# LayerNorm reciprocals on the vector engine split into quarters, moved into attention's gaps and rescheduled across engines

A Trainium2 kernel in raw Bass, reviewed for correctness before it was run.

## The reference

~~~python
import numpy as np
import jax
import jax.numpy as jnp
def _softmax(x, axis=-1):
    return jax.nn.softmax(x, axis=axis)
def _gelu(x):
    return jax.nn.gelu(x, approximate=True)
def _silu(x):
    return jax.nn.silu(x)
def _sigmoid(x):
    return jax.nn.sigmoid(x)
def _layernorm(x, axis=-1, eps=1e-05):
    m = jnp.mean(x, axis=axis, keepdims=True)
    v = jnp.var(x, axis=axis, keepdims=True)
    return (x - m) / jnp.sqrt(v + eps)
def _scatter_add(tgt, idx, src, axis=0):
    return tgt.at[idx].add(src)
def _segment_sum(src, seg, n):
    return jax.ops.segment_sum(src, seg, n)
kernel_name = 'mk_macaron_d1_jaxref_r4_3b79d4'
def setup_inputs(seed: int=0):
    np.random.seed(seed)
    _w = jnp.asarray
    def _L0_attn_setup():
        import jax, jax.numpy as jnp
        import numpy as np
        from jax import lax
        B, T, HID, NH = (4, 512, 256, 16)
        D = HID // NH
        LN_EPS = 1e-05
        NORM_EPS = 1e-06
        key = jax.random.key(seed)
        ks = jax.random.split(key, 3)
        s = 0.02
        return {'x': jax.random.normal(ks[0], (B, T, HID), jnp.float32), 'ln_g': jnp.ones((HID,), jnp.float32), 'ln_b': jnp.zeros((HID,), jnp.float32), 'w_qkvb': jax.random.normal(ks[1], (HID, 4 * HID), jnp.float32) * s, 'b_qkvb': jnp.zeros((4 * HID,), jnp.float32), 'w_out': jax.random.normal(ks[2], (HID, HID), jnp.float32) * s, 'b_out': jnp.zeros((HID,), jnp.float32)}
    _L0_attn_in = _L0_attn_setup()
    def _L0_ffn_setup():
        import jax, jax.numpy as jnp
        import numpy as np
        D_IN, D_HID = (256, 1024)
        def _ternary(key, shape):
            return jax.random.randint(key, shape, -1, 2).astype(jnp.float32)
        def _tlin(x, w, s):
            return jnp.einsum('bsi,oi->bso', x, w) * s
        key = jax.random.key(seed)
        ks = jax.random.split(key, 12)
        inv = lambda fan: 1.0 / np.sqrt(fan).astype(np.float32)
        return {'x': jax.random.normal(ks[0], (4, 512, D_IN), dtype=jnp.float32), 'w1_w': _ternary(ks[1], (D_HID, D_IN)), 'w1_s': jax.random.uniform(ks[2], (D_HID,), dtype=jnp.float32) * inv(D_IN), 'w2_w': _ternary(ks[3], (D_HID, D_IN)), 'w2_s': jax.random.uniform(ks[4], (D_HID,), dtype=jnp.float32) * inv(D_IN), 'h1_w': _ternary(ks[5], (D_HID, D_HID)), 'h1_s': jax.random.uniform(ks[6], (D_HID,), dtype=jnp.float32) * inv(D_HID), 'h2_w': _ternary(ks[7], (D_HID, D_HID)), 'h2_s': jax.random.uniform(ks[8], (D_HID,), dtype=jnp.float32) * inv(D_HID), 'w3_w': _ternary(ks[9], (D_IN, D_HID)), 'w3_s': jax.random.uniform(ks[10], (D_IN,), dtype=jnp.float32) * inv(D_HID)}
    _L0_ffn_in = _L0_ffn_setup()
    _d = {'L0_attn_x': _L0_attn_in['x'], 'L0_attn_ln_g': _L0_attn_in['ln_g'], 'L0_attn_ln_b': _L0_attn_in['ln_b'], 'L0_attn_w_qkvb': _L0_attn_in['w_qkvb'], 'L0_attn_b_qkvb': _L0_attn_in['b_qkvb'], 'L0_attn_w_out': _L0_attn_in['w_out'], 'L0_attn_b_out': _L0_attn_in['b_out'], 'L0_ffn_w1_w': _L0_ffn_in['w1_w'], 'L0_ffn_w1_s': _L0_ffn_in['w1_s'], 'L0_ffn_w2_w': _L0_ffn_in['w2_w'], 'L0_ffn_w2_s': _L0_ffn_in['w2_s'], 'L0_ffn_h1_w': _L0_ffn_in['h1_w'], 'L0_ffn_h1_s': _L0_ffn_in['h1_s'], 'L0_ffn_h2_w': _L0_ffn_in['h2_w'], 'L0_ffn_h2_s': _L0_ffn_in['h2_s'], 'L0_ffn_w3_w': _L0_ffn_in['w3_w'], 'L0_ffn_w3_s': _L0_ffn_in['w3_s']}
    _x0 = _d['L0_attn_x']
    _d['L0_attn_x'] = jax.random.normal(jax.random.fold_in(jax.random.key(seed), 1), (4, 1024, 256), dtype=_x0.dtype)
    del _x0
    return _d
def reference(L0_attn_x, L0_attn_ln_g, L0_attn_ln_b, L0_attn_w_qkvb, L0_attn_b_qkvb, L0_attn_w_out, L0_attn_b_out, L0_ffn_w1_w, L0_ffn_w1_s, L0_ffn_w2_w, L0_ffn_w2_s, L0_ffn_h1_w, L0_ffn_h1_s, L0_ffn_h2_w, L0_ffn_h2_s, L0_ffn_w3_w, L0_ffn_w3_s):
    def _L0_attn_ref(x, ln_g, ln_b, w_qkvb, b_qkvb, w_out, b_out):
        import jax, jax.numpy as jnp
        import numpy as np
        from jax import lax
        B, T, HID, NH = (4, 512, 256, 16)
        D = HID // NH
        LN_EPS = 1e-05
        NORM_EPS = 1e-06
        b, t = x.shape[:2]
        mu = jnp.mean(x, axis=-1, keepdims=True)
        var = jnp.mean((x - mu) ** 2, axis=-1, keepdims=True)
        normed = (x - mu) * lax.rsqrt(var + LN_EPS) * ln_g + ln_b
        proj = normed @ w_qkvb + b_qkvb
        q, k, v, beta_pre = jnp.split(proj, 4, axis=-1)
        beta = jax.nn.sigmoid(beta_pre)
        def heads(a):
            return a.reshape(b, t, NH, D).transpose(1, 0, 2, 3)
        q, k, v, beta = (heads(q), heads(k), heads(v), heads(beta))
        k = k / jnp.maximum(jnp.linalg.norm(k, axis=-1, keepdims=True), NORM_EPS)
        S0 = jnp.zeros((b, NH, D, D), x.dtype)
        def step(S, inp):
            q_t, k_t, v_t, beta_t = inp
            retrieval = jnp.einsum('bhij,bhj->bhi', S, k_t)
            S = S + jnp.einsum('bhi,bhj->bhij', beta_t * (v_t - retrieval), k_t)
            o_t = jnp.einsum('bhij,bhj->bhi', S, q_t)
            return (S, o_t)
        _, out_t = lax.scan(step, S0, (q, k, v, beta))
        scan_out = out_t.transpose(1, 0, 2, 3).reshape(b, t, NH * D)
        return x + scan_out @ w_out + b_out
    def _L0_ffn_ref(x, w1_w, w1_s, w2_w, w2_s, h1_w, h1_s, h2_w, h2_s, w3_w, w3_s):
        import jax, jax.numpy as jnp
        import numpy as np
        D_IN, D_HID = (256, 1024)
        def _ternary(key, shape):
            return jax.random.randint(key, shape, -1, 2).astype(jnp.float32)
        def _tlin(x, w, s):
            return jnp.einsum('bsi,oi->bso', x, w) * s
        h = jax.nn.silu(_tlin(x, w1_w, w1_s)) * _tlin(x, w2_w, w2_s)
        h = jax.nn.gelu(_tlin(h, h1_w, h1_s), approximate=False)
        h = jax.nn.gelu(_tlin(h, h2_w, h2_s), approximate=False)
        return _tlin(h, w3_w, w3_s)
    x = L0_attn_x
    x = x + 0.5 * _L0_ffn_ref(_layernorm(x, axis=-1), L0_ffn_w1_w, L0_ffn_w1_s, L0_ffn_w2_w, L0_ffn_w2_s, L0_ffn_h1_w, L0_ffn_h1_s, L0_ffn_h2_w, L0_ffn_h2_s, L0_ffn_w3_w, L0_ffn_w3_s)
    x = x + _L0_attn_ref(_layernorm(x, axis=-1), L0_attn_ln_g, L0_attn_ln_b, L0_attn_w_qkvb, L0_attn_b_qkvb, L0_attn_w_out, L0_attn_b_out)
    x = x + 0.5 * _L0_ffn_ref(_layernorm(x, axis=-1), L0_ffn_w1_w, L0_ffn_w1_s, L0_ffn_w2_w, L0_ffn_w2_s, L0_ffn_h1_w, L0_ffn_h1_s, L0_ffn_h2_w, L0_ffn_h2_s, L0_ffn_w3_w, L0_ffn_w3_s)
    return x
_drawn_inputs = setup_inputs
def setup_inputs(seed=0):
    import zlib
    import numpy as np
    out = dict(_drawn_inputs(seed))
    spreads = {'L0_attn_ln_g': (1.0, 0.2),
     'L0_attn_ln_b': (0.0, 0.1),
     'L0_attn_b_qkvb': (0.0, 0.1),
     'L0_attn_b_out': (0.0, 0.1)}
    factors = {}
    for name, (base, spread) in spreads.items():
        noise = np.random.default_rng([zlib.crc32(name.encode()), seed]).standard_normal(out[name].shape)
        drawn = base * np.exp(spread * noise) if base else spread * noise
        out[name] = jnp.asarray(drawn.astype(out[name].dtype))
    for name, factor in factors.items():
        out[name] = (out[name] * factor).astype(out[name].dtype)
    return out
~~~

## The kernel before

This version passed the check below.

Parts that the change does not touch are left out, as marked.

~~~python
from contextlib import ExitStack
import concourse.bass as bass
from concourse import mybir
F32 = mybir.dt.float32
F16 = mybir.dt.float16
ALU = mybir.AluOpType
ACT = mybir.ActivationFunctionType
AX = mybir.AxisListType
P = 128
B, T, HID = 4, 1024, 256
NH, D = 16, 16
FF = 1024
LN_EPS = 1e-5
NORM_EPS = 1e-6
KT_IN = HID // P
KT_FF = FF // P
SLAB_T = 128
SLABS = T // SLAB_T
N = B * SLAB_T
C = 16
CH = SLAB_T // C
HP = P // D
QUADS = P // 32
GB = KT_IN * B
GP = GB // 2
ITEMS = GP * CH
RUNS = 2 * ITEMS
COLS = KT_IN * N
HALVES = 2
HCH = CH // HALVES
HRUNS = RUNS // HALVES
RING = 4
PAR = {}
for _name, _n in (("w1_s", KT_FF), ("w2_s", KT_FF), ("h1_s", KT_FF), ("h2_s", KT_FF), ("w3_s", KT_IN),
                  ("ln_g", KT_IN), ("ln_b", KT_IN), ("b_qkvb", 4 * KT_IN), ("b_out", KT_IN)):
    PAR[_name] = (sum(n for _, n in PAR.values()), _n)
NPAR = sum(n for _, n in PAR.values())
W_AT = {}
for _name, _n in (("w1", KT_IN * FF), ("w2", KT_IN * FF), ("h1", KT_FF * FF), ("h2", KT_FF * FF), ("w3", KT_FF * HID)):
    W_AT[_name] = (sum(n for _, n in W_AT.values()), _n)
W_COLS = sum(n for _, n in W_AT.values())
W_PIECE = 2048
W_PIECES = W_COLS // W_PIECE
W_STAGES = 3
W_DONE = {name: -(-(at + n) // W_PIECE) for name, (at, n) in W_AT.items()}
KK = [(t, t) for t in range(1, C)]
QK = [(t, t + 1) for t in range(C)]
KK_AT = [HRUNS * t * (t - 1) // 2 for t in range(C + 1)]
DOTS = HALVES * (len(KK) + len(QK))
DOT_KK = [h * len(KK) for h in range(HALVES)]
DOT_QK = [HALVES * len(KK) + h * len(QK) for h in range(HALVES)]
PAIR_BUFFERS = 4
L1, L2, L3, LO = 0, 2 * KT_FF, 2 * KT_FF + 4 * KT_FF, 2 * KT_FF + 8 * KT_FF
SLOTS = LO + KT_FF
FFN_BANKS = 4
FFN_S, FFN_V = 4 * KT_FF, KT_IN
FFN_U = FFN_S + FFN_V
UNITS = 3 * KT_FF
ATT_BANKS = 2
PROJ = [2, 3, 0, 1, 6, 7, 4, 5]
ATT_USES = "SSSS" + "VV" + "SSSS" + "V" * DOTS + "VV"
U_PROJ = [0, 1, 2, 3, 6, 7, 8, 9]
U_NORM = 4
U_DOTS = 10
U_OUT = U_DOTS + DOTS
ATT_U = len(ATT_USES)
AV, AS = ATT_USES.count("V"), ATT_USES.count("S")
STEP_KNORM = 1
CHUNK_STEPS = 2 + 2 * (C - 1) + 1
ATT_STEPS = STEP_KNORM + CH * CHUNK_STEPS + 1
TICKS = 2 * SLOTS
ACT_LAG, POOL_LAG = 1, 2
E_PROJ = [19, 20, 21, 22, 25, 26, 27, 28]
E_NORM = 24
E_RETR = [33] + [54 + 14 * c for c in range(CH - 1)]
E_STATE = [E_RETR[0] + 19] + [e + 12 for e in E_RETR[1:]]
E_OUT = 170
LN_ATT = dict(sum=0, mean=3, square=5, sq_sum=7, var=9, root=14, apply=16, y_root=22, low=26)
LN_B = dict(sum=30, mean=32, square=36, sq_sum=37, var=40, root=54, apply=68, y_root=69, low=70)
LN_NEXT = dict(sum=108, mean=110, square=122, sq_sum=123, var=126, root=135, apply=149, y_root=150, low=152)
LN_LAST = dict(sum=18, mean=19, square=20, sq_sum=21, var=22, root=24, apply=30, low=30)
LN_SECOND = dict(sum=46, mean=48, square=50, sq_sum=51, var=54, root=60, apply=70, low=80)
BESIDE_B, BESIDE_NEXT = (None, 0, 1), (5, 6, 7)
BOTH, ONE_FIRST, ONE_LAST = (TICKS, 1, 1), (SLOTS, 24, 19), (SLOTS, 1, 31)
def ticks_of(slot, kind):
    slots, head_slots, head_ticks = kind
    def upto(x):
        if x <= head_slots:
            return x * head_ticks // head_slots
        return head_ticks + (x - head_slots) * (TICKS - head_ticks) // (slots - head_slots)
    return range(upto(slot), upto(slot + 1))
def is_zero(v):
    return isinstance(v, int) and v == 0
def reads(who, j):
    return ATT_USES[:j + 1].count(who)
def dots_beside(c):
    if 1 <= c < HCH:
        return range(DOT_KK[1] + 5 * (c - 1), DOT_KK[1] + 5 * c)
    if c >= HCH:
        return range(DOT_QK[0] + 4 * (c - HCH), DOT_QK[0] + 4 * (c - HCH) + 4)
    return range(0)
OUT_STEP = 11
TAKE_STEPS = range(5, C, 2)
PAIR_LEAD = 4
DOT_TICK = {DOT_KK[0] + i: E_RETR[0] + 3 + i for i in range(len(KK))}
for _c in range(CH):
    DOT_TICK.update({q: E_RETR[_c] + 3 + 3 * i // 2 for i, q in enumerate(dots_beside(_c))})
DOT_TICK.update({DOT_QK[1] + i: E_STATE[-1] + 2 + i for i in range(len(QK))})
def dots_at(tick):
    return [q for q, e in DOT_TICK.items() if e == tick]
# ... lines 111 to 116 left out
def build(nc, x, w, wqkvb, wout, par, out):
    with ExitStack() as ctx:
        def sb(name, shape, dt=F32):
            return ctx.enter_context(nc.sbuf_tensor(name, shape, dt))
        def bank(name):
            return ctx.enter_context(nc.psum_tensor(name, [P, 512], F32))
        def sem(name):
            return ctx.enter_context(nc.semaphore(name))
# ... lines 125 to 135 left out
        X = sb("X", [P, RING, KT_IN, N])
        xc = sb("xc", [P, KT_IN, N])
        xn = sb("xn", [P, KT_IN, N])
        feature_sum = sb("feature_sum", [P, N])
        roots = sb("roots", [P, 2, N])
        xn_hi = sb("xn_hi", [P, KT_IN, N], F16)
        xn_lo = sb("xn_lo", [P, KT_IN, N], F16)
# ... lines 143 to 146 left out
        KQ = sb("KQ", [P, 2, COLS])
        V = sb("V", [P, COLS])
        beta = sb("beta", [P, COLS])
        U = sb("U", [P, COLS])
        O = sb("O", [P, COLS])
# ... lines 152 to 154 left out
        NK = sb("NK", [P, HALVES, KK_AT[C]])
# ... lines 156 to 166 left out
        ffn_bank = [bank(f"ffn_bank{i}") for i in range(FFN_BANKS)]
        ln_bank = bank("ln_bank")
        att_bank = [bank(f"att_bank{i}") for i in range(ATT_BANKS)]
        state_bank = bank("state_bank")
# ... lines 171 to 174 left out
        masks_step, masks_ready, side_ready, consts_ready, state_zeroed, w_ready = (sem(n) for n in (
            "masks_step", "masks_ready", "side_ready", "consts_ready", "state_zeroed", "w_ready"))
        ln_summed, ln_filled, ln_read, ln_squared, ln_sq_summed, ln_inverted, ln_rooted, ln_normed = (sem(n) for n in (
            "ln_summed", "ln_filled", "ln_read", "ln_squared", "ln_sq_summed", "ln_inverted", "ln_rooted", "ln_normed"))
        ln_hi, ln_lo = sem("ln_hi"), sem("ln_lo")
        ffn_filled, ffn_read, ffn_added = sem("ffn_filled"), sem("ffn_read"), sem("ffn_added")
        hid_mixed, hid_hi_ready, hid_lo_ready = sem("hid_mixed"), sem("hid_hi_ready"), sem("hid_lo_ready")
        att_filled, att_read_v, att_read_s = sem("att_filled"), sem("att_read_v"), sem("att_read_s")
        att_offset, att_normed, k_rooted, y_inverted, y_rooted = (sem(n) for n in (
            "att_offset", "att_normed", "k_rooted", "y_inverted", "y_rooted"))
        y_scaled, y_added, k_ready, k_turned, pairs_ready, kz_ready = (sem(n) for n in (
            "y_scaled", "y_added", "k_ready", "k_turned", "pairs_ready", "kz_ready"))
# ... lines 187 to 192 left out
        def weight(name, k, m):
            at, n = W_AT[name]
            width = HID if name == "w3" else FF
            a = at + k * width + m * P
            return w_sb[:, a:a + P]
# ... lines 198 to 201 left out
        def half(ap, h):
            return ap.rearrange("p (g h r t) -> p g h r t", h=HALVES, r=2 * HCH, t=C)[:, :, h, :, :]
        def at_chunk(ap, c):
            return ap.rearrange("p (g c b t) -> p g c b t", c=CH, b=2, t=C)[:, :, c, :, :]
        def packed(ap, n):
            return ap.rearrange("p (g r w) -> p g r w", g=GP, w=n)
        def nk_row(t, c):
            row = NK[:, c // HCH, KK_AT[t]:KK_AT[t + 1]]
            return row.rearrange("p (g c b t) -> p g c b t", c=HCH, b=2, t=t)[:, :, c % HCH, :, :]
        def four(ap):
            return ap.rearrange("p (g b) t -> p g b t", b=2)
# ... lines 213 to 218 left out
        FIRST, SECOND = (0, 0, 0), (1, 2, 1)
# ... lines 220 to 222 left out
        def run(eng, alone, iteration):
            second = (1, 1, "ffn1", 1, 0)
            alone(FIRST, (0, 0, "ffn1", 0, 0), second)
            iteration(0, ONE_FIRST, SECOND, None, (2, 0, "att", None, 0), None, (3, 2, "ffn1", 2, 1))
            with eng.Fori(1, SLABS - 2) as s:
                a, b = calls_of(s)
                iteration(s, BOTH, a, b, (s * 3 + 1, s, "att", None, s),
                          (s * 3 + 2, s - 1, "ffn2", b[0], s + 1), (s * 3 + 3, s + 2, "ffn1", s * 2 + 2, s + 1))
            s = SLABS - 2
            a, b = calls_of(s)
            iteration(s, BOTH, a, b, (s * 3 + 1, s, "att", None, s), (s * 3 + 2, s - 1, "ffn2", b[0], s + 1),
                      (s * 3 + 3, s + 1, "att", None, s + 1))
            iteration(s + 1, ONE_LAST, None, LAST2, None, (s * 3 + 4, s, "ffn2", LAST2[0], s + 2), None)
            alone(LAST, (s * 3 + 5, s + 1, "ffn2", LAST[0], s + 2), None)
        def in_order(s, kind, a, b, jobs, attention, ln, ffn, lag=0):
            calls = [c for c in (a, b) if c]
            for slot in range(kind[0]):
                for tick in ticks_of(slot, kind):
                    for job, at in zip(jobs, (LN_ATT, LN_B if a else LN_LAST, LN_NEXT)):
                        if job:
                            for part in [p for p, e in at.items() if e == tick]:
                                ln(part, job)
                    attention(s, tick)
                k = slot - lag
                if k >= 0:
                    ffn(calls[k // SLOTS], k % SLOTS)
        def by_itself(call, job, second, ln, ffn, lag=0):
            for part in LN_SECOND:
                ln(part, job)
            for k in range(SLOTS):
                if second:
                    for part in [p for p, e in LN_SECOND.items() if e == k]:
                        ln(part, second)
                if k >= lag:
                    ffn(call, k - lag)
        @block.sync
        def _(sp):
# ... lines 260 to 287 left out
            for s in range(SLABS - RING, SLABS):
                sp.wait_ge(ffn_added, ((2 * s + 3 if s < SLABS - 2 else SLABS + s) + 1) * FFN_V)
                store(s, s % RING)
            sp.wait_ge(stored, 16 * SLABS)
        @block.gpsimd
        def _(pool):
# ... lines 294 to 304 left out
            pool.wait_ge(side_ready, 3)
            def ln(part, job):
                i, s, kind, n, _ = job
                if part == "sum":
# ... lines 309 to 312 left out
                    else:
                        pool.wait_ge(ffn_added, FFN_V if is_zero(s) else (2 * SLABS - 3) * FFN_V if isinstance(s, int) and s == SLABS - 1
                                     else s * (2 * FFN_V) + 0)
                    if not is_zero(i):
                        pool.wait_ge(ln_read, i * 2)
                    pool.tensor_tensor(feature_sum[:, :].unsqueeze(1), slab(s)[:, 0:1, :], slab(s)[:, 1:2, :], ALU.add).then_inc(ln_summed, 1)
                if part == "sq_sum":
                    pool.wait_ge(ln_squared, i * 1 + 1)
                    sq = xn if kind == "att" else gate
                    pool.tensor_tensor(feature_sum[:, :], sq[:, 0, :], sq[:, 1, :], ALU.add).then_inc(ln_sq_summed, 1)
                if part == "low" and kind != "att":
                    pool.wait_ge(ln_hi, n * 1 + 1)
                    pool.tensor_tensor(xn_lo[:, :, :], xn[:, :, :], xn_hi[:, :, :], ALU.subtract).then_inc(ln_lo, 1)
                if part == "low" and kind == "att":
                    pool.wait_ge(y_rooted, s * 1 + 1)
                    pool.tensor_tensor(xc[:, :, :], xc[:, :, :], both(roots[:, 0, :]), ALU.mult).then_inc(y_scaled, 1)
                    pool.wait_ge(y_scaled, s * 1 + 1)
                    resid = slab(s + RING)
                    pool.tensor_tensor(resid, resid, xc[:, :, :], ALU.add).then_inc(y_added, 1)
            def low(n, u):
                layer, m = divmod(u, KT_FF)
                pool.wait_ge(hid_hi_ready, n * UNITS + (u + 1))
                pool.tensor_tensor(hid_lo[layer % 2][:, m, :], hid[:, u % 3, :], hid_hi[layer % 2][:, m, :],
                                   ALU.subtract).then_inc(hid_lo_ready, 1)
            def ffn(call, k):
                n, _, _ = call
                if k < L2 and k % 2:
                    m = k // 2
                    pool.wait_ge(ffn_read, n * FFN_S + (2 * m + 2))
                    pool.tensor_tensor(hid[:, m % 3, :], hid[:, m % 3, :], gate[:, m % 2, :], ALU.mult).then_inc(hid_mixed, 1)
                    if m >= 1:
                        low(n, m - 1)
                elif k == L2:
                    low(n, KT_FF - 1)
                elif L2 <= k < LO and k % 8 == 7:
                    u = KT_FF + (k - L2) // 8 * 2
                    low(n, u)
                    low(n, u + 1)
            def make_pairs(s, q):
                of_q, h, t, w = dot(q)
                if q == 0:
                    pool.wait_ge(k_ready, s * KT_IN + KT_IN)
                if q >= PAIR_BUFFERS:
                    pool.wait_ge(att_filled, s * ATT_U + (U_DOTS + q - PAIR_BUFFERS + 1))
                later = half(KQ[:, 1 if of_q else 0, :], h)[:, :, :, t:t + 1].to_broadcast([P, GP, 2 * HCH, w])
                pool.tensor_tensor(packed(pair(pairs, q), w), later, half(KQ[:, 0, :], h)[:, :, :, 0:w], ALU.mult).then_inc(pairs_ready, 1)
            def make_kz(s, c):
# ... lines 360 to 366 left out
            def attention(s, e):
                for q in dots_at(e + PAIR_LEAD):
                    make_pairs(s, q)
                for c in range(CH):
                    if e == E_RETR[c] + 3:
                        if c == 0:
                            pool.wait_ge(k_turned, s * 1 + 1)
                        make_kz(s, c)
            def alone(call, job, second):
                by_itself(call, job, second, ln, ffn, POOL_LAG)
            def iteration(s, kind, a, b, *jobs):
                in_order(s, kind, a, b, jobs, attention, ln, ffn, POOL_LAG)
            run(pool, alone, iteration)
        @block.scalar
        def _(act):
            act.wait_ge(par_loaded, 16)
            act.mul(w3_half[:, :], par_sb[:, PAR["w3_s"][0]:PAR["w3_s"][0] + KT_IN], 0.5).then_inc(consts_ready, 1)
            act.mul(ln_gain[:, :], par_sb[:, PAR["ln_g"][0]:PAR["ln_g"][0] + KT_IN],
                    (1.0 + LN_EPS) ** -0.5).then_inc(consts_ready, 1)
            act.wait_ge(consts_ready, 2)
            def ln(part, job):
                i, s, kind, _, _ = job
                if part == "square":
                    act.wait_ge(ln_read, i * 2 + 1)
                    sq = xn if kind == "att" else gate
                    act.activation(sq[:, :, :], xc[:, :, :], ACT.Square).then_inc(ln_squared, 1)
                if part == "root":
                    act.wait_ge(ln_inverted, i * 1 + 1)
                    r = roots[:, 1 if kind == "att" else 0, :]
                    act.activation(r, r, ACT.Sqrt).then_inc(ln_rooted, 1)
                if part == "y_root" and kind == "att":
                    act.wait_ge(y_inverted, s * 1 + 1)
                    act.activation(roots[:, 0, :], roots[:, 0, :], ACT.Sqrt).then_inc(y_rooted, 1)
                if part == "apply":
                    act.wait_ge(ln_normed, i * 1 + 1)
                    if kind == "att":
                        for k in range(KT_IN):
                            act.activation(xn[:, k, :], xn[:, k, :], ACT.Identity, scale=ln_gain[:, k:k + 1],
                                           bias=p("ln_b", k)).then_inc(att_normed, 1)
                    else:
                        act.copy(xn_hi[:, :, :], xn[:, :, :]).then_inc(ln_hi, 1)
            def high(n, u):
# ... lines 409 to 411 left out
                act.copy(hid_hi[layer % 2][:, m, :], hid[:, u % 3, :]).then_inc(hid_hi_ready, 1)
            def ffn(call, k):
                n, off, _ = call
                if k < L2:
                    m = k // 2
                    act.wait_ge(ffn_filled, n * FFN_U + (k + 1))
                    if k % 2 == 0:
                        if m >= 2:
                            act.wait_ge(hid_mixed, n * KT_FF + (m - 1))
                        act.activation(gate[:, m % 2, :], ffn_ps(off, k), ACT.Silu, scale=p("w1_s", m)).then_inc(ffn_read, 1)
                    else:
                        if m >= 3:
                            act.wait_ge(hid_lo_ready, n * UNITS + (m - 2))
# ... lines 425 to 427 left out
                elif k == L2:
                    high(n, KT_FF - 1)
                elif L2 <= k < LO and k % 8 == 7:
                    u = KT_FF + (k - L2) // 8 * 2
                    for i in range(2):
# ... lines 433 to 441 left out
            def project(s, i):
# ... lines 443 to 448 left out
                if which == 1:
                    act.activation(k_sq[:, cols], ps, ACT.Square, bias=p("b_qkvb", j))
                act.activation(dest, ps, ACT.Sigmoid if which == 3 else ACT.Identity, bias=p("b_qkvb", j)).then_inc(att_read_s, 1)
            def attention(s, e):
                for i in range(len(PROJ)):
# ... lines 454 to 458 left out
                for c in range(CH):
                    if e == E_RETR[c] + 5:
                        act.wait_ge(resid_ready, s * CH + (c + 1))
                        act.copy(at_chunk(O[:, :], c), four(retr_ps.rearrange("p (g w) -> p g w", w=2 * C)[:, :, C:2 * C])).then_inc(q_saved, 1)
            def alone(call, job, second):
                by_itself(call, job, second, ln, ffn, ACT_LAG)
            def iteration(s, kind, a, b, *jobs):
                in_order(s, kind, a, b, jobs, attention, ln, ffn, ACT_LAG)
            run(act, alone, iteration)
        @block.vector
        def _(dve):
            dve.wait_ge(masks_ready, 2)
            of_head = head_ones[:, :].rearrange("p (q b w) -> p q b w", b=2, w=D)[:, :, :, 0]
            nc.vector.tensor_reduce(quad_ones[:, :], of_head, AX.X, ALU.add).then_inc(side_ready, 1)
            nc.vector.tensor_reduce(side_ones[:, :], of_head.rearrange("p q b -> p b q"), AX.X, ALU.add).then_inc(side_ready, 1)
            nc.vector.tensor_scalar(head_minus[:, :], head_ones[:, :], -1.0, None, ALU.mult).then_inc(side_ready, 1)
            dve.wait_ge(consts_ready, 2)
            dve.wait_ge(state_zeroed, 1)
            dve.wait_ge(side_ready, 3)
            def convert(i):
                a = i % W_STAGES * W_PIECE
                dve.wait_ge(w_staged, 16 * (i + 1))
                nc.vector.tensor_copy(w_sb[:, i * W_PIECE:(i + 1) * W_PIECE], stage[:, a:a + W_PIECE]).then_inc(w_ready, 1)
            def ln_center(job):
                i, s, _, _, ys = job
                if not is_zero(ys):
                    dve.wait_ge(y_added, ys * 1)
                dve.wait_ge(ln_filled, i * 2 + 1)
                nc.vector.tensor_tensor(xc[:, :, :], slab(s), both(ln_bank[:, :]), ALU.subtract).then_inc(ln_read, 1)
            def ln_invert(job):
                i, s, kind, _, _ = job
                dve.wait_ge(ln_filled, i * 2 + 2)
                r = roots[:, 0, :]
                if kind == "att":
                    r = roots[:, 1, :]
                    nc.vector.tensor_scalar(r, ln_bank[:, :], LN_EPS * LN_EPS / (1 + LN_EPS), None, ALU.add).then_inc(att_offset, 1)
                nc.vector.tensor_scalar(roots[:, 0, :], ln_bank[:, :], LN_EPS, None, ALU.add).then_inc(ln_read, 1)
                if kind == "att":
                    dve.wait_ge(att_offset, s * 1 + 1)
                else:
                    dve.wait_ge(ln_read, i * 2 + 2)
                nc.vector.reciprocal(r, r).then_inc(ln_inverted, 1)
            def ln_norm(job):
                i, s, kind, _, ys = job
                dve.wait_ge(ln_rooted, i * 1 + 1)
                if not is_zero(ys):
                    dve.wait_ge(att_read_s, ys * AS)
                r = roots[:, 1 if kind == "att" else 0, :]
                nc.vector.tensor_tensor(xn[:, :, :], xc[:, :, :], both(r), ALU.mult).then_inc(ln_normed, 1)
                if kind == "att":
                    dve.wait_ge(ln_read, i * 2 + 2)
                    nc.vector.reciprocal(roots[:, 0, :], roots[:, 0, :]).then_inc(y_inverted, 1)
            def ffn_out(call):
                n, off, s = call
                xs = slab(s)
                for m in range(KT_IN):
                    j = FFN_S + m
                    dve.wait_ge(ffn_filled, n * FFN_U + (j + 1))
                    nc.vector.scalar_tensor_tensor(xs[:, m, :], ffn_ps(off, j), w3_half[:, m:m + 1],
                                                   xs[:, m, :], ALU.mult, ALU.add).then_inc(ffn_added, 1)
            def use(s, j):
                dve.wait_ge(att_filled, s * ATT_U + (j + 1))
                return att_bank[j % ATT_BANKS]
            def key_invert(s):
                for g in range(KT_IN):
                    ps = use(s, U_NORM + g)
                    nc.vector.tensor_scalar(k_sq[:, g * N:(g + 1) * N], ps[:, :], NORM_EPS * NORM_EPS, None, ALU.max).then_inc(att_read_v, 1)
                dve.wait_ge(att_read_v, s * AV + reads("V", U_NORM + 1))
                nc.vector.reciprocal(k_sq[:, :], k_sq[:, :]).then_inc(att_step, 1)
            def key_scale(s):
                dve.wait_ge(k_rooted, s * 1 + 1)
                for g in range(KT_IN):
                    cols = slice(g * N, (g + 1) * N)
                    nc.vector.tensor_tensor(KQ[:, 0, cols], k_raw[:, cols], k_sq[:, cols], ALU.mult).then_inc(k_ready, 1)
                dve.wait_ge(k_ready, s * KT_IN + KT_IN)
                nc.vector.transpose(KTr[:, :, :].rearrange("p i w -> p (i w)"), KQ[:, 0, :]).then_inc(k_turned, 1)
            def take_dots(s, q):
                of_q, h, t, w = dot(q)
                ps = packed(use(s, U_DOTS + q)[:, 0:HRUNS * w], w)
                if not of_q:
                    nc.vector.tensor_tensor(packed(NK[:, h, KK_AT[t]:KK_AT[t + 1]], w), ps,
                                            half(beta[:, :], h)[:, :, :, t:t + 1].to_broadcast([P, GP, 2 * HCH, w]),
                                            ALU.mult).then_inc(att_read_v, 1)
                    return
                buf = packed(qk_u[:, q % 2, 0:HRUNS * w], w)
                nc.vector.tensor_tensor(buf, ps, half(U[:, :], h)[:, :, :, 0:w], ALU.mult).then_inc(att_read_v, 1)
                dve.wait_ge(att_read_v, s * AV + reads("V", U_DOTS + q))
                done = nc.vector.tensor_reduce(half(O_in[:, :], h)[:, :, :, t], buf, AX.X, ALU.add)
                if q == DOTS - 1:
                    done.then_inc(att_step, 1)
            def chunk(s, c, beside, call):
                count = [STEP_KNORM + c * CHUNK_STEPS]
                def step(ins):
                    count[0] += 1
                    ins.then_inc(att_step, 1)
                def last_step():
                    dve.wait_ge(att_step, s * ATT_STEPS + count[0])
                if c == HCH:
                    dve.wait_ge(att_read_v, s * AV + reads("V", U_DOTS + DOT_KK[c // HCH] + len(KK) - 1))
                if c == 0:
                    dve.wait_ge(att_read_s, s * AS + AS)
                    dve.wait_ge(y_added, s * 1 + 1)
                dots = list(dots_beside(c))
                dve.wait_ge(retr_ready, s * CH + (c + 1))
                retr = retr_ps.rearrange("p (g w) -> p g w", w=2 * C)[:, :, 0:C]
                nc.vector.tensor_tensor(four(resid[:, :, :]), at_chunk(V[:, :], c), four(retr), ALU.subtract).then_inc(resid_ready, 1)
                dve.wait_ge(resid_ready, s * CH + (c + 1))
                heads = terms[:, :, :, 0].rearrange("p t g -> p g t")
                step(nc.vector.tensor_tensor(four(heads), four(resid[:, :, :]), at_chunk(beta[:, :], c), ALU.mult))
                u = at_chunk(U[:, :], c)
                last_step()
                step(nc.vector.tensor_copy(u[:, :, :, 0], four(terms[:, 0, :, 0:1])[:, :, :, 0]))
                for t in range(1, C):
                    if c == 0:
                        take_dots(s, DOT_KK[0] + t - 1)
                        dve.wait_ge(att_read_v, s * AV + reads("V", U_DOTS + DOT_KK[0] + t - 1))
                    last_step()
                    step(nc.vector.tensor_tensor(four(terms[:, t, :, 1:t + 1]), nk_row(t, c), u[:, :, :, 0:t], ALU.mult))
                    last_step()
                    step(nc.vector.tensor_reduce(u[:, :, :, t], four(terms[:, t, :, 0:t + 1]), AX.X, ALU.add))
                    if call and t == OUT_STEP:
                        ffn_out(call)
                    if dots and t in TAKE_STEPS:
                        take_dots(s, dots.pop(0))
                last_step()
                nc.vector.transpose(UTr[:, :, :], u.rearrange("p g b t -> p g (b t)")).then_inc(u_turned, 1)
                dve.wait_ge(u_turned, s * CH + (c + 1))
                nc.vector.tensor_tensor(Uz[:, :, :, :], UTr[:, :, :].unsqueeze(2).to_broadcast([P, GP, 2, 32]),
                                        side_ones[:, :].unsqueeze(1).unsqueeze(3).to_broadcast([P, GP, 2, 32]),
                                        ALU.mult).then_inc(u_ready, 1)
                for q in dots:
                    take_dots(s, q)
                beside()
                dve.wait_ge(dstate_ready, s * CH + (c + 1))
                step(nc.vector.tensor_tensor(state[:, :, :], state[:, :, :], dstate_ps.rearrange("p (g w) -> p g w", w=32), ALU.add))
                last_step()
                nc.vector.tensor_tensor(state_bd[:, :, :].rearrange("p g (q w) -> p g q w", w=32),
                                        state[:, :, :].unsqueeze(2).to_broadcast([P, GB, QUADS, 32]),
                                        head_ones[:, :].rearrange("p (q w) -> p q w", w=32).unsqueeze(1).to_broadcast([P, GB, QUADS, 32]),
                                        ALU.mult).then_inc(state_ready, 1)
            def att_out(s):
                for q in range(DOT_QK[1], DOTS):
                    take_dots(s, q)
                dve.wait_ge(att_step, (s + 1) * ATT_STEPS)
                dve.wait_ge(q_saved, s * CH + CH)
                nc.vector.tensor_tensor(O[:, :], O[:, :], O_in[:, :], ALU.add).then_inc(o_ready, 1)
                xs = slab(s)
                for m in range(KT_IN):
                    ps = use(s, U_OUT + m)
                    nc.vector.scalar_tensor_tensor(xs[:, m, :], ps[:, :], p("b_out", m), xs[:, m, :],
                                                   ALU.add, ALU.add).then_inc(att_read_v, 1)
            def alone(call, job, second):
                ln_center(job)
                ln_invert(job)
                ln_norm(job)
                if second:
                    for i in range(W_PIECES):
                        convert(i)
                    ln_center(second)
                    ln_invert(second)
                    ln_norm(second)
                ffn_out(call)
            def iteration(s, kind, a, b, att_job, b_job, next_job):
                if att_job:
                    ln_center(att_job)
                    ln_invert(att_job)
                    ln_norm(att_job)
                if not a:
                    ln_center(b_job)
                    ln_invert(b_job)
                key_invert(s)
                if not a:
                    ln_norm(b_job)
                key_scale(s)
                if a and b:
                    ln_center(b_job)
                dve.wait_ge(att_read_s, s * AS + 6)
                for c in range(CH):
                    def beside():
                        for job, chunks in ((b_job if a else None, BESIDE_B), (next_job, BESIDE_NEXT)):
                            if job and c in chunks:
                                (ln_center, ln_invert, ln_norm)[chunks.index(c)](job)
                    chunk(s, c, beside, a if c == HCH - 1 and b else None)
                att_out(s)
                ffn_out(b or a)
            run(dve, alone, iteration)
        @block.tensor
        def _(pe):
            def ln(part, job):
                i = job[0]
                if part == "mean":
                    pe.wait_ge(ln_summed, i * 1 + 1)
                    if not is_zero(i):
                        pe.wait_ge(ln_read, i * 2)
                if part == "var":
                    pe.wait_ge(ln_sq_summed, i * 1 + 1)
                if part in ("mean", "var"):
                    nc.tensor.matmul(ln_bank[:, :], average[:, :], feature_sum[:, :], start=True, stop=True).then_inc(ln_filled, 1)
            def bank_free(call, j):
                n, _, _ = call
                i = j - FFN_BANKS
                if i >= 0:
                    pe.wait_ge(ffn_read, n * FFN_S + (i + 1))
                elif not is_zero(n):
                    if i + FFN_V >= 0:
                        pe.wait_ge(ffn_added, n * FFN_V + (i + 1))
                    else:
                        pe.wait_ge(ffn_read, n * FFN_S + (i + FFN_V + 1))
            def ffn(call, k, starting=False):
                n, off, _ = call
                def loaded(name):
                    if starting:
                        pe.wait_ge(w_ready, W_DONE[name])
                if k < L2:
                    m, up = divmod(k, 2)
                    if k == 0:
                        loaded("w2")
                        pe.wait_ge(ln_lo, n * 1 + 1)
                    bank_free(call, k)
                    name = "w2" if up else "w1"
                    for kk in range(KT_IN):
                        for part, v in enumerate((xn_hi, xn_lo)):
                            mm = nc.tensor.matmul(ffn_ps(off, k), weight(name, kk, m), v[:, kk, :],
                                                  start=kk == 0 and part == 0, stop=kk == KT_IN - 1 and part == 1)
                    mm.then_inc(ffn_filled, 1)
                    return
                layer, name = (0, "h1") if k < L3 else (1, "h2") if k < LO else (2, "w3")
                pair, kk = divmod(k - (L2, L3, LO)[layer], KT_FF)
                if kk == 0:
                    if pair == 0:
                        loaded(name)
                    for i in range(2):
                        bank_free(call, 2 * KT_FF + layer * KT_FF + 2 * pair + i)
                if pair == 0:
                    pe.wait_ge(hid_lo_ready, n * UNITS + (layer * KT_FF + kk + 1))
                for i in range(2):
                    j = 2 * KT_FF + layer * KT_FF + 2 * pair + i
                    for part, v in enumerate((hid_hi[layer % 2], hid_lo[layer % 2])):
                        mm = nc.tensor.matmul(ffn_ps(off, j), weight(name, kk, 2 * pair + i), v[:, kk, :],
                                              start=kk == 0 and part == 0, stop=kk == KT_FF - 1 and part == 1)
                    if kk == KT_FF - 1:
                        mm.then_inc(ffn_filled, 1)
            def att_use(s, j):
                i = j - ATT_BANKS
                if i >= 0:
                    if ATT_USES[i] == "V":
                        pe.wait_ge(att_read_v, s * AV + reads("V", i))
                    else:
                        pe.wait_ge(att_read_s, s * AS + reads("S", i))
                elif not is_zero(s):
                    pe.wait_ge(att_read_v, s * AV + (i + 1))
                return att_bank[j % ATT_BANKS]
# ... lines 711 to 715 left out
            def dots(s, q):
                pe.wait_ge(pairs_ready, s * DOTS + (q + 1))
                ps, w = att_use(s, U_DOTS + q), HRUNS * dot(q)[3]
                ones = head_ones if dot(q)[0] else head_minus
                nc.tensor.matmul(ps[:, 0:w], ones[:, :], pair(pairs, q), start=True, stop=True).then_inc(att_filled, 1)
            def retrieve(s, c):
# ... lines 722 to 742 left out
            def attention(s, e):
# ... lines 744 to 760 left out
                if e == E_OUT:
                    att_out(s)
            def alone(call, job, second):
                by_itself(call, job, second, ln, lambda c, k: ffn(c, k, second is not None))
            def iteration(s, kind, a, b, *jobs):
                if is_zero(s):
# ... lines 767 to 771 left out
def kernel(**inputs):
# ... lines 773 to 791 left out
    args = [nc.dram_tensor(f"in_{n}", list(a.shape), F32, kind="ExternalInput").ap() for n, a in arrays.items()]
    out = nc.dram_tensor("out", list(x.shape), F32, kind="ExternalOutput").ap()
# ... lines 794 to 798 left out
~~~

## The change

The change fills the vector engine's idle gaps during the delta-rule attention chunks with LayerNorm work. `ln_invert` becomes `ln_offset` plus a reciprocal that can run in four column quarters. For the ffn2 norm those pieces sit inside chunk 0's triangular solve; for the next slab's norm they are spread over chunks 4 to 6 through `beside("d")` and `beside("r")`. The tick tables `LN_B` and `LN_NEXT` move so that Pool, ScalarE and TensorE deliver sums, squares and roots in time for the new places.

~~~diff
--- before.py
+++ after.py
@@ -75,13 +75,16 @@
 E_RETR = [33] + [54 + 14 * c for c in range(CH - 1)]
 E_STATE = [E_RETR[0] + 19] + [e + 12 for e in E_RETR[1:]]
 E_OUT = 170
 LN_ATT = dict(sum=0, mean=3, square=5, sq_sum=7, var=9, root=14, apply=16, y_root=22, low=26)
-LN_B = dict(sum=30, mean=32, square=36, sq_sum=37, var=40, root=54, apply=68, y_root=69, low=70)
-LN_NEXT = dict(sum=108, mean=110, square=122, sq_sum=123, var=126, root=135, apply=149, y_root=150, low=152)
+LN_B = dict(sum=29, mean=31, square=35, sq_sum=36, var=43, root=51, apply=68, y_root=69, low=70)
+LN_NEXT = dict(sum=80, mean=84, square=97, sq_sum=98, var=101, root=139, apply=155, y_root=156, low=157)
 LN_LAST = dict(sum=18, mean=19, square=20, sq_sum=21, var=22, root=24, apply=30, low=30)
 LN_SECOND = dict(sum=46, mean=48, square=50, sq_sum=51, var=54, root=60, apply=70, low=80)
-BESIDE_B, BESIDE_NEXT = (None, 0, 1), (5, 6, 7)
+QUARTERS = 4
+SOLVE_B = {8: "offset", 9: 0, 10: 1, 11: 2, 12: 3}
+BESIDE_B = {(1, "d"): "norm"}
+BESIDE_NEXT = {(3, "d"): "center", (4, "d"): "offset", (4, "r"): 0, (5, "d"): 1, (5, "r"): 2, (6, "d"): 3, (7, "d"): "norm"}
 BOTH, ONE_FIRST, ONE_LAST = (TICKS, 1, 1), (SLOTS, 24, 19), (SLOTS, 1, 31)
 def ticks_of(slot, kind):
     slots, head_slots, head_ticks = kind
     def upto(x):
@@ -484,21 +487,35 @@
                 if not is_zero(ys):
                     dve.wait_ge(y_added, ys * 1)
                 dve.wait_ge(ln_filled, i * 2 + 1)
                 nc.vector.tensor_tensor(xc[:, :, :], slab(s), both(ln_bank[:, :]), ALU.subtract).then_inc(ln_read, 1)
-            def ln_invert(job):
+            def ln_offset(job):
                 i, s, kind, _, _ = job
                 dve.wait_ge(ln_filled, i * 2 + 2)
-                r = roots[:, 0, :]
                 if kind == "att":
-                    r = roots[:, 1, :]
-                    nc.vector.tensor_scalar(r, ln_bank[:, :], LN_EPS * LN_EPS / (1 + LN_EPS), None, ALU.add).then_inc(att_offset, 1)
+                    nc.vector.tensor_scalar(roots[:, 1, :], ln_bank[:, :], LN_EPS * LN_EPS / (1 + LN_EPS), None, ALU.add).then_inc(att_offset, 1)
                 nc.vector.tensor_scalar(roots[:, 0, :], ln_bank[:, :], LN_EPS, None, ALU.add).then_inc(ln_read, 1)
-                if kind == "att":
-                    dve.wait_ge(att_offset, s * 1 + 1)
+            def ln_recip(job, quarter=None):
+                i, s, kind, _, _ = job
+                if not quarter:
+                    if kind == "att":
+                        dve.wait_ge(att_offset, s * 1 + 1)
+                    else:
+                        dve.wait_ge(ln_read, i * 2 + 2)
+                r = roots[:, 1 if kind == "att" else 0, :]
+                if quarter is not None:
+                    r = r[:, quarter * N // QUARTERS:(quarter + 1) * N // QUARTERS]
+                done = nc.vector.reciprocal(r, r)
+                if quarter in (None, QUARTERS - 1):
+                    done.then_inc(ln_inverted, 1)
+            def ln_invert(job):
+                ln_offset(job)
+                ln_recip(job)
+            def ln_part(job, part):
+                if part in ("center", "offset", "norm"):
+                    dict(center=ln_center, offset=ln_offset, norm=ln_norm)[part](job)
                 else:
-                    dve.wait_ge(ln_read, i * 2 + 2)
-                nc.vector.reciprocal(r, r).then_inc(ln_inverted, 1)
+                    ln_recip(job, part)
             def ln_norm(job):
                 i, s, kind, _, ys = job
                 dve.wait_ge(ln_rooted, i * 1 + 1)
                 if not is_zero(ys):
@@ -545,9 +562,9 @@
                 dve.wait_ge(att_read_v, s * AV + reads("V", U_DOTS + q))
                 done = nc.vector.tensor_reduce(half(O_in[:, :], h)[:, :, :, t], buf, AX.X, ALU.add)
                 if q == DOTS - 1:
                     done.then_inc(att_step, 1)
-            def chunk(s, c, beside, call):
+            def chunk(s, c, beside, call, job):
                 count = [STEP_KNORM + c * CHUNK_STEPS]
                 def step(ins):
                     count[0] += 1
                     ins.then_inc(att_step, 1)
@@ -575,8 +592,10 @@
                     last_step()
                     step(nc.vector.tensor_tensor(four(terms[:, t, :, 1:t + 1]), nk_row(t, c), u[:, :, :, 0:t], ALU.mult))
                     last_step()
                     step(nc.vector.tensor_reduce(u[:, :, :, t], four(terms[:, t, :, 0:t + 1]), AX.X, ALU.add))
+                    if job and t in SOLVE_B:
+                        ln_part(job, SOLVE_B[t])
                     if call and t == OUT_STEP:
                         ffn_out(call)
                     if dots and t in TAKE_STEPS:
                         take_dots(s, dots.pop(0))
@@ -587,16 +606,17 @@
                                         side_ones[:, :].unsqueeze(1).unsqueeze(3).to_broadcast([P, GP, 2, 32]),
                                         ALU.mult).then_inc(u_ready, 1)
                 for q in dots:
                     take_dots(s, q)
-                beside()
+                beside("d")
                 dve.wait_ge(dstate_ready, s * CH + (c + 1))
                 step(nc.vector.tensor_tensor(state[:, :, :], state[:, :, :], dstate_ps.rearrange("p (g w) -> p g w", w=32), ALU.add))
                 last_step()
                 nc.vector.tensor_tensor(state_bd[:, :, :].rearrange("p g (q w) -> p g q w", w=32),
                                         state[:, :, :].unsqueeze(2).to_broadcast([P, GB, QUADS, 32]),
                                         head_ones[:, :].rearrange("p (q w) -> p q w", w=32).unsqueeze(1).to_broadcast([P, GB, QUADS, 32]),
                                         ALU.mult).then_inc(state_ready, 1)
+                beside("r")
             def att_out(s):
                 for q in range(DOT_QK[1], DOTS):
                     take_dots(s, q)
                 dve.wait_ge(att_step, (s + 1) * ATT_STEPS)
@@ -633,13 +653,13 @@
                 if a and b:
                     ln_center(b_job)
                 dve.wait_ge(att_read_s, s * AS + 6)
                 for c in range(CH):
-                    def beside():
-                        for job, chunks in ((b_job if a else None, BESIDE_B), (next_job, BESIDE_NEXT)):
-                            if job and c in chunks:
-                                (ln_center, ln_invert, ln_norm)[chunks.index(c)](job)
-                    chunk(s, c, beside, a if c == HCH - 1 and b else None)
+                    def beside(gap, c=c):
+                        for job, parts in ((b_job if a else None, BESIDE_B), (next_job, BESIDE_NEXT)):
+                            if job and (c, gap) in parts:
+                                ln_part(job, parts[c, gap])
+                    chunk(s, c, beside, a if c == HCH - 1 and b else None, b_job if c == 0 and a else None)
                 att_out(s)
                 ffn_out(b or a)
             run(dve, alone, iteration)
         @block.tensor
~~~

## The check

The check is the build for the chip, then a run in the instruction-level simulator with its race detector on. The run must end, and the outputs must be finite and agree with the reference within bounds. The ways it can end:

A. it passes
B. a data race: two accesses to the same memory (SBUF, PSUM or DRAM) that nothing orders, a PSUM bank conflict among them
C. a semaphore race: a wait that different increments can meet, or an increment or clear that is not ordered with a wait and can change what the wait sees
D. deadlock or hang: instructions wait on each other for ever, whether the build finds the cycle, the simulator stops, or the run times out
E. NaN or inf turns up in an output or on the way
F. wrong values: finite, but they differ from the reference by more than the check allows
G. a read of memory that was never written or still holds another tile's data, or an access out of bounds
H. the build refuses the kernel: no space, an operand or instruction that the hardware rules do not allow, or a check of the builder such as low-precision accumulation
I. the chip stops the program with an error

## The review, before the run

**Quarter reciprocals.** `if not quarter` covers both `None` and 0, so quarter 0 waits for the offset write and quarters 1 to 3 follow it on the same engine. Only quarter 3 (or the whole) increments `ln_inverted`, so there is still one increment per job. A last-instruction increment that covers earlier DVE work is already used by the QK reductions. Slices of 128 of 512 columns cover `roots` exactly. Safe.

**`roots`, `xc`, `xn`, `ln_bank`.** The b job's center waits for `y_added` of s+1, which follows Pool's read of `roots[:, 0, :]`. The next job's offset follows b's norm on DVE. Pool's `low` at tick 70 precedes its `sum` at 80, which leads to mean, center and norm, so `xn` is free. `var` follows center through the `ln_read`, square and `sq_sum` chain. Safe.

**LN_B in chunk 0.** `var` is at PE tick 43, issued before the dots of tick 43 that t=8 takes, and center precedes the chunks. Quarter 3 falls at t=12 and the root at 51; norm is at `(1, "d")`. There is no cycle. The square at 35 writes `gate` after call a's gate phase, which ends near slot 17. Safe.

**Other paths.** Iteration 0 has `b_job` None, and the last iteration uses the undivided `ln_invert`. In iteration 0, tick 97 falls near slot 55, past the gate phase.

**LN_NEXT and `gate`: least trusted.** For ffn jobs the scratch is `sq = xn if kind == "att" else gate`. The FFN's first 16 slots use that same `gate[:, m % 2, :]`. With `BOTH`, tick equals slot and call b starts at slot 88. The old square at 122 was past that phase; the new `square=97, sq_sum=98` lies inside it.

- ScalarE lags by 1. Slot 96 runs k=7 (m=3), and slot 97 then squares into both halves of `gate`, waiting only for `ln_read`.
- Pool lags by 2. Its m=3 product reads `gate[:, 1, :]` in slot 97, after `ffn_read` reaches 8 for that call.
- Both follow ScalarE's k=7, and nothing shown orders them against each other. If the hidden tail of k=7 calls `high(n, 2)`, that proves only that m=2 was mixed; `hid_mixed` for m=3 is not awaited until later. The DVE center that gates the square depends on Pool only up to its pair work around tick 87.
- After the square, ScalarE's k=8 Silu writes `gate[:, 0, :]` waiting for `hid_mixed` of 3 in that call. Pool's `sq_sum` still has to read that half, and no semaphore protects it.

These are two unordered pairs, ScalarE write against Pool read, starting at s=1, where the next job is `ffn1`. Wrong gate products or a wrong variance could follow, but the detector should object first.

**Second fault, later: s=6.** There the next job is `att` for slab 7, so Pool's `sum` at tick 80 waits for `(2 * SLABS - 3) * FFN_V` = 26 on `ffn_added`. Without call a (n=12) the count is 24. DVE adds the last two in chunk 3 at `OUT_STEP`, which needs PE's w3 result from slot 87.

- PE stops at `mean=84`, waiting for this very sum.
- Pool's `low` for units 22 and 23 comes only at its slot 81, behind the blocked wait, and w3 needs them.

That is a cycle between Pool, PE and DVE. The old tick 108 came after `ffn_out(a)`. It would hang the run if it got that far, but the race at s=1 is five iterations earlier.

**Numerics and build.** The operations and dtypes are unchanged, and no new memory is allocated.

Chances: A 3%, B 63%, C 2%, D 25%, E 1%, F 5%, G 0%, H 1%, I 0%.

Forecast: B

## The result

The version failed with a data race.

~~~text
RaceCondition: Single-core race (core 0)
WRITE(gate) without proper synchronization with prior op WRITE(gate) which is Activation instruction #235, but this WRITE is only synchronized with Activation instructions through #233.
Prior Instruction I-2459 : ACT Activation wait:S[hid_mixed]>=R[Activation_tmp_2451] out=[dt.float32@gate_set+512:[[1024, 128], [1, 512]]] in=[dt.float32@ffn_bank0_set:[[512, 128], [1, 512]], 0, dt.float32@par_sb_set+3:[[48, 128], [1, 1]], 0] func=ActivationFunctionType.Silu  update:S[ffn_read]++1
Current Instruction I-2478 : ACT Activation wait:S[ln_read]>=R[Activation_tmp_2475] out=[dt.float32@gate_set:[[1024, 128], [1, 1024]]] in=[dt.float32@xc_set:[[1024, 128], [1, 1024]], 0, 1, 0] func=ActivationFunctionType.Square  update:S[ln_squared]++1
~~~

## The repair

A later version passed the same check. Against the failing version:

~~~diff
--- before.py
+++ after.py
@@ -72,24 +72,26 @@
 ACT_LAG, POOL_LAG = 1, 2
 E_PROJ = [19, 20, 21, 22, 25, 26, 27, 28]
 E_NORM = 24
 E_RETR = [33] + [54 + 14 * c for c in range(CH - 1)]
 E_STATE = [E_RETR[0] + 19] + [e + 12 for e in E_RETR[1:]]
 E_OUT = 170
 LN_ATT = dict(sum=0, mean=3, square=5, sq_sum=7, var=9, root=14, apply=16, y_root=22, low=26)
 LN_B = dict(sum=29, mean=31, square=35, sq_sum=36, var=43, root=51, apply=68, y_root=69, low=70)
 LN_NEXT = dict(sum=80, mean=84, square=97, sq_sum=98, var=101, root=139, apply=155, y_root=156, low=157)
+LN_NEXT_ATT = dict(sum=108, mean=110, square=124, sq_sum=125, var=128, root=140, apply=154, y_root=158, low=161)
 LN_LAST = dict(sum=18, mean=19, square=20, sq_sum=21, var=22, root=24, apply=30, low=30)
 LN_SECOND = dict(sum=46, mean=48, square=50, sq_sum=51, var=54, root=60, apply=70, low=80)
 QUARTERS = 4
 SOLVE_B = {8: "offset", 9: 0, 10: 1, 11: 2, 12: 3}
 BESIDE_B = {(1, "d"): "norm"}
 BESIDE_NEXT = {(3, "d"): "center", (4, "d"): "offset", (4, "r"): 0, (5, "d"): 1, (5, "r"): 2, (6, "d"): 3, (7, "d"): "norm"}
+BESIDE_NEXT_ATT = {(5, "d"): "center", (6, "d"): "invert", (7, "d"): "norm"}
 BOTH, ONE_FIRST, ONE_LAST = (TICKS, 1, 1), (SLOTS, 24, 19), (SLOTS, 1, 31)
 def ticks_of(slot, kind):
     slots, head_slots, head_ticks = kind
     def upto(x):
         if x <= head_slots:
             return x * head_ticks // head_slots
         return head_ticks + (x - head_slots) * (TICKS - head_ticks) // (slots - head_slots)
     return range(upto(slot), upto(slot + 1))
 def is_zero(v):
@@ -231,23 +233,28 @@
                 a, b = calls_of(s)
                 iteration(s, BOTH, a, b, (s * 3 + 1, s, "att", None, s),
                           (s * 3 + 2, s - 1, "ffn2", b[0], s + 1), (s * 3 + 3, s + 2, "ffn1", s * 2 + 2, s + 1))
             s = SLABS - 2
             a, b = calls_of(s)
             iteration(s, BOTH, a, b, (s * 3 + 1, s, "att", None, s), (s * 3 + 2, s - 1, "ffn2", b[0], s + 1),
                       (s * 3 + 3, s + 1, "att", None, s + 1))
             iteration(s + 1, ONE_LAST, None, LAST2, None, (s * 3 + 4, s, "ffn2", LAST2[0], s + 2), None)
             alone(LAST, (s * 3 + 5, s + 1, "ffn2", LAST[0], s + 2), None)
+        def squares(job):
+            ys = job[4]
+            return gate if isinstance(ys, int) and ys == SLABS else xn
         def in_order(s, kind, a, b, jobs, attention, ln, ffn, lag=0):
             calls = [c for c in (a, b) if c]
             for slot in range(kind[0]):
                 for tick in ticks_of(slot, kind):
                     for job, at in zip(jobs, (LN_ATT, LN_B if a else LN_LAST, LN_NEXT)):
+                        if job and job[2] == "att" and at is LN_NEXT:
+                            at = LN_NEXT_ATT
                         if job:
                             for part in [p for p, e in at.items() if e == tick]:
                                 ln(part, job)
                     attention(s, tick)
                 k = slot - lag
                 if k >= 0:
                     ffn(calls[k // SLOTS], k % SLOTS)
         def by_itself(call, job, second, ln, ffn, lag=0):
             for part in LN_SECOND:
@@ -315,19 +322,19 @@
                         pool.wait_ge(att_read_v, (s + 1) * AV)
                     else:
                         pool.wait_ge(ffn_added, FFN_V if is_zero(s) else (2 * SLABS - 3) * FFN_V if isinstance(s, int) and s == SLABS - 1
                                      else s * (2 * FFN_V) + 0)
                     if not is_zero(i):
                         pool.wait_ge(ln_read, i * 2)
                     pool.tensor_tensor(feature_sum[:, :].unsqueeze(1), slab(s)[:, 0:1, :], slab(s)[:, 1:2, :], ALU.add).then_inc(ln_summed, 1)
                 if part == "sq_sum":
                     pool.wait_ge(ln_squared, i * 1 + 1)
-                    sq = xn if kind == "att" else gate
+                    sq = squares(job)
                     pool.tensor_tensor(feature_sum[:, :], sq[:, 0, :], sq[:, 1, :], ALU.add).then_inc(ln_sq_summed, 1)
                 if part == "low" and kind != "att":
                     pool.wait_ge(ln_hi, n * 1 + 1)
                     pool.tensor_tensor(xn_lo[:, :, :], xn[:, :, :], xn_hi[:, :, :], ALU.subtract).then_inc(ln_lo, 1)
                 if part == "low" and kind == "att":
                     pool.wait_ge(y_rooted, s * 1 + 1)
                     pool.tensor_tensor(xc[:, :, :], xc[:, :, :], both(roots[:, 0, :]), ALU.mult).then_inc(y_scaled, 1)
                     pool.wait_ge(y_scaled, s * 1 + 1)
                     resid = slab(s + RING)
@@ -385,19 +392,19 @@
             act.wait_ge(par_loaded, 16)
             act.mul(w3_half[:, :], par_sb[:, PAR["w3_s"][0]:PAR["w3_s"][0] + KT_IN], 0.5).then_inc(consts_ready, 1)
             act.mul(ln_gain[:, :], par_sb[:, PAR["ln_g"][0]:PAR["ln_g"][0] + KT_IN],
                     (1.0 + LN_EPS) ** -0.5).then_inc(consts_ready, 1)
             act.wait_ge(consts_ready, 2)
             def ln(part, job):
                 i, s, kind, _, _ = job
                 if part == "square":
                     act.wait_ge(ln_read, i * 2 + 1)
-                    sq = xn if kind == "att" else gate
+                    sq = squares(job)
                     act.activation(sq[:, :, :], xc[:, :, :], ACT.Square).then_inc(ln_squared, 1)
                 if part == "root":
                     act.wait_ge(ln_inverted, i * 1 + 1)
                     r = roots[:, 1 if kind == "att" else 0, :]
                     act.activation(r, r, ACT.Sqrt).then_inc(ln_rooted, 1)
                 if part == "y_root" and kind == "att":
                     act.wait_ge(y_inverted, s * 1 + 1)
                     act.activation(roots[:, 0, :], roots[:, 0, :], ACT.Sqrt).then_inc(y_rooted, 1)
                 if part == "apply":
@@ -505,20 +512,20 @@
                 if quarter is not None:
                     r = r[:, quarter * N // QUARTERS:(quarter + 1) * N // QUARTERS]
                 done = nc.vector.reciprocal(r, r)
                 if quarter in (None, QUARTERS - 1):
                     done.then_inc(ln_inverted, 1)
             def ln_invert(job):
                 ln_offset(job)
                 ln_recip(job)
             def ln_part(job, part):
-                if part in ("center", "offset", "norm"):
-                    dict(center=ln_center, offset=ln_offset, norm=ln_norm)[part](job)
+                if isinstance(part, str):
+                    dict(center=ln_center, offset=ln_offset, invert=ln_invert, norm=ln_norm)[part](job)
                 else:
                     ln_recip(job, part)
             def ln_norm(job):
                 i, s, kind, _, ys = job
                 dve.wait_ge(ln_rooted, i * 1 + 1)
                 if not is_zero(ys):
                     dve.wait_ge(att_read_s, ys * AS)
                 r = roots[:, 1 if kind == "att" else 0, :]
                 nc.vector.tensor_tensor(xn[:, :, :], xc[:, :, :], both(r), ALU.mult).then_inc(ln_normed, 1)
@@ -649,19 +656,20 @@
                 key_invert(s)
                 if not a:
                     ln_norm(b_job)
                 key_scale(s)
                 if a and b:
                     ln_center(b_job)
                 dve.wait_ge(att_read_s, s * AS + 6)
                 for c in range(CH):
                     def beside(gap, c=c):
-                        for job, parts in ((b_job if a else None, BESIDE_B), (next_job, BESIDE_NEXT)):
+                        beside_next = BESIDE_NEXT_ATT if next_job and next_job[2] == "att" else BESIDE_NEXT
+                        for job, parts in ((b_job if a else None, BESIDE_B), (next_job, beside_next)):
                             if job and (c, gap) in parts:
                                 ln_part(job, parts[c, gap])
                     chunk(s, c, beside, a if c == HCH - 1 and b else None, b_job if c == 0 and a else None)
                 att_out(s)
                 ffn_out(b or a)
             run(dve, alone, iteration)
         @block.tensor
         def _(pe):
             def ln(part, job):
~~~

## Which parts matter

Each of these was run through the same check:

- only the part of the repair at lines 81 to 81 (from `LN_LAST = dict(sum=18, mean=19, square=20, sq_sum=21, var=22, root=24,`) of the failing version: failed with a data race, as before
- only the part of the repair at lines 87 to 87 (from `BOTH, ONE_FIRST, ONE_LAST = (TICKS, 1, 1), (SLOTS, 24, 19), (SLOTS, 1,`) of the failing version: failed with a data race, as before
- the repair without its part at lines 324 to 324 (from `sq = xn if kind == "att" else gate`) of the failing version: read memory that it had not written, or went out of bounds ("RuntimeError: Attempt to read data for sbuf tensor gate (id: 24) accessed memory that's uninitialized")
- the repair without its part at lines 394 to 394 (from `sq = xn if kind == "att" else gate`) of the failing version: read memory that it had not written, or went out of bounds ("RuntimeError: Attempt to read data for sbuf tensor xn (id: 19) accessed memory that's uninitialized")
- the repair without its part at lines 514 to 658 (from `if part in ("center", "offset", "norm"):`) of the failing version: deadlocked ("DeadlockException: Deadlock detected! / simulate(): machine quiescent with 52 timeline(s) still parked — deadlock: /   core 0 I-11356: parked on DeviceAcquire { device: Engine { engine: PE, component: WAIT_STAGE }, role: OTHER, parts: DeviceParts { mask: 65535, mode: 0 } }")

## Why

**Fault.** `LN_NEXT` moved the next slab's square from tick 122 to `square=97, sq_sum=98`. For an ffn job, the failing version squares into `gate` (`sq = xn if kind == "att" else gate`). The FFN uses that same buffer for its first `L2` = 16 slots.

With `BOTH`, tick equals slot, `SLOTS` is 88 and call b starts at slot 88. ScalarE lags by one:

- Slot 95 runs k=6, m=3: `act.activation(gate[:, m % 2, :], ...)` writes half 1.
- Slot 96 runs k=7.
- Slot 97 opens with the Square, which writes all of `gate` after waiting only for `ln_read`.

At the old tick 122, the last Silu (k=14, slot 103) was long past.

**The message.** The prior Silu writes `gate_set+512`, which is half 1, with its scale at `par_sb_set+3`, which is `w1_s` with m=3. That is k=6. The Square writes `gate_set` over 1024 elements. Its wait compares against a register, so it belongs to the `Fori` body; the trip is not shown.

Both instructions are on ScalarE. The detector does not accept issue order between these two and wants a semaphore path, which reached only #233 while the Silu is #235. This fits k=7 waiting, in hidden lines, for the m=2 product, which follows k=5. That link is an inference.

The same placement leaves at least two cross-engine pairs that the message does not name:

- Pool's m=3 product reads half 1 against the Square.
- Pool's `sq_sum` reads half 0 against the Silu of k=8, which waits only for three products.

**What removes it.** `squares(job)`, used at lines 324 and 394, sends the square to `xn` unless `ys` is the integer `SLABS`. Jobs in the loop then never touch `gate`, so the conflict is gone and not merely hidden.

`xn` is free at that point. Pool's `low` at 70 precedes its `sum` at 80, which leads through PE's mean and DVE's center to `ln_read`. `gate` remains for the last two jobs; for the first of them `LN_LAST` squares at 20, amid the projections at ticks 19 to 28.

Both sites must change. Without line 324, Pool reads a `gate` never written; without line 394, it reads an `xn` never written. The repair without lines 514 to 658 deadlocked and reported no race, so the DVE part is not what removes the race. `squares` applied alone was not run.

**The other parts.** Inserting only `LN_NEXT_ATT` (line 81) or only `BESIDE_NEXT_ATT` (line 87) left the race: these are tables nobody reads yet. Together with the `at is LN_NEXT` switch and the DVE choice, they give an attention next job its late schedule.

The failing version's early schedule would probably hang at s=6. There Pool's `sum` at 80 needs `ffn_added` 26. PE stops at `mean=84`, before the w3 work of slot 87 that supplies the last two. This is not run.

The deadlock in the run without 514 to 658 is a different mismatch. On DVE, the center still stands in chunk 3, before that chunk's state update. On PE, the chunk-4 retrieval (tick 96) stands before the mean (tick 110). DVE would wait for the mean while PE waits at the retrieval for the state. The retrieval's wait is in hidden lines. That run shows the Pool, PE and DVE placements must move together; it does not show the failing version's own hang.

## On a chip

The reported pair itself may be harmless, since the Trainium skill ("TensorE: Matmul & The Clock Gate") calls ScalarE's queue strict FIFO, but nothing shown measures such a write after write on a chip. The same placement also lets ScalarE overwrite `gate` while Pool still has to read it, for the m=3 product and for `sq_sum`. In the printed code no semaphore orders those, so a chip could compute a wrong hidden value or a wrong variance without any error.

## The review in hindsight

The forecast was right, and so was the cause. The deciding step was to turn ticks into FFN slots: call b starts at slot 88, so "the new `square=97, sq_sum=98` lies inside" the gate phase.

The pairs it listed hold by the printed code, but the list is incomplete. It wrote "These are two unordered pairs, ScalarE write against Pool read" and "Both follow ScalarE's k=7", and named no pair of ScalarE with itself. The detector reported such a pair, the Silu of k=6 and the Square.

The code gave a sign beforehand. ScalarE waits on its own semaphore with `act.wait_ge(consts_ready, 2)`, and DVE waits on its own increments in `last_step()`. In raw Bass, same-engine waits are often required.

The hang at s=6 was predicted as a later fault. The repair's separate `LN_NEXT_ATT` table agrees with it, but no run above tests it, because the race stops the failing version first.

## What to carry to other kernels

When a stage moves in a static schedule, translate its new tick into the slot of every engine, and list which borrowed scratch buffers are in use there. Check a write into shared scratch for a semaphore path from every earlier write as well as every read, the same engine's included, because this race detector did not take ScalarE's issue order as enough. Change the writer and reader of such a buffer together, and move a stage's place on all engines together: the repairs above that left out one side read unwritten memory or deadlocked.
